# A change to a kernel

A Trainium2 kernel in raw Bass. Each change is traced through the code before it is run; then its result is given, and at the end why.

## The inputs

The reference program's inputs, by name, type and shape:

~~~text
L0_attn_x: float32 [2, 4096, 512]
L0_attn_Wk: float32 [512, 512]
L0_attn_Wr: float32 [512, 512]
L0_attn_Wo: float32 [512, 512]
L0_attn_time_decay: float32 [512]
L0_attn_time_first: float32 [512]
L0_ffn_gamma1: float32 [512]
L0_ffn_Wq: float32 [512, 512]
L0_ffn_bq: float32 [512]
L0_ffn_Wdown: float32 [512, 64]
L0_ffn_bdown: float32 [64]
L0_ffn_Wup: float32 [64, 1024]
L0_ffn_bup: float32 [1024]
L0_ffn_Wo: float32 [512, 512]
L0_ffn_bo: float32 [512]
L0_ffn_gamma2: float32 [512]
L0_ffn_Wg: float32 [512, 8]
L0_ffn_bg: float32 [8]
L0_ffn_We: float32 [8, 512, 512]
~~~

## The kernel

This version passes the check below. Parts that the changes do not touch are left out, as marked.

~~~python
from contextlib import ExitStack
import numpy as np
import concourse.bass as bass
from concourse import mybir
P = 128
B, L, C = 2, 4096, 512
T = 256
SUB = T // P
NT = B * L // T
CB = C // P
H, HD = 16, 32
LAT = 64
E = 8
G = 32
NJ = T // G
# ... lines 16 to 25 stand in the diff
F32, F16, I32 = mybir.dt.float32, mybir.dt.float16, mybir.dt.int32
RMAX = bass.bass_isa.ReduceOp.max
class Tile:
    def __init__(self, n, par, chunk):
# ... lines 30 to 34 left out
class Steps:
    def __init__(self, sem, unit=1, **counts):
        self.sem, self.unit, self.first, self.total = sem, unit, {}, 0
        for step, count in counts.items():
            self.first[step] = (self.total, count)
            self.total += count
    def done(self, tile, step, k=-1):
        first, count = self.first[step]
        assert k < count
        k = k % count
        return self.sem, tile.n * (self.total * self.unit) + (first + k + 1) * self.unit
# ... lines 46 to 48 left out
IX = {name: n for n, name in enumerate(FIRST)}
BQ, BD, BU = 8, 9, 10
O_, C_, Q_, K_ = 8, 9, 10, 11
# ... lines 52 to 64 left out
ATT_USES = ([("T", 0), ("T", 1), ("D", 0), ("Q", 0), ("Q", 1), ("K", 0), ("K", 1), ("V", 0), ("V", 1),
# ... lines 66 to 68 left out
ATT_RING = 4
ATT_BANK = {use: n % ATT_RING for n, use in enumerate(ATT_USES)}
TURNED_M = ATT_BANK["M", 7]
def att_before(use):
# ... lines 73 to 76 left out
    for m in range(len(ATT_USES) - 1, -1, -1):
        if ATT_BANK[ATT_USES[m]] == ATT_BANK[use]:
            return ATT_USES[m], True
PE_ORDER = [
    ("mix_turn", 0), ("moe", 0), ("moe", 1), ("att_turn", 0), ("mix_k", 0), ("att_latent", 0), ("att_q", 0),
    ("moe", 2), ("att_up", 0), ("mix_v", 0), ("moe", 3), ("moe", 4), ("moe", 5), ("att_max", 0), ("att_max", 1),
    ("att_max", 2), ("att_max", 3), ("moe", 6), ("att_m", 0), ("moe", 7), ("moe", 8), ("att_scores", 0),
    ("att_scores", 1), ("moe", 9), ("att_probs", 0), ("att_scores", 2), ("att_probs", 1), ("att_scores", 3),
    ("att_probs", 2), ("att_scores", 4), ("moe", 10), ("att_probs", 3), ("att_scores", 5), ("att_probs", 4),
    ("moe", 11), ("att_scores", 6), ("att_probs", 5), ("att_scores", 7), ("att_probs", 6), ("att_probs", 7),
    ("moe", 12), ("moe", 13), ("att_project", 0), ("moe", 14), ("moe", 15), ("att_turn2", 0), ("mix_project", 0),
    ("att_gate", 0),
# ... lines 89 to 95 stand in the diff
    ("att_probs", 3), ("att_probs", 4), ("mix_sum", 1), ("mix_value", 1), ("moe", 10), ("att_probs", 5), ("moe", 11),
    ("att_probs", 6), ("att_probs", 7), ("att_back", 0), ("mix_scan", 1), ("mix_rec", 2), ("moe", 12), ("moe", 13),
    ("att_project", 0), ("mix_rec", 3), ("mix_gate", 1), ("moe", 14), ("mix_split", 1), ("pre_stats", 0), ("moe", 15),
    ("pre_norm", 0), ("att_turn2", 0), ("mix_project", 0),
# ... lines 100 to 106 stand in the diff
    ("att_back", 0), ("moe", 12), ("moe", 13), ("moe", 14), ("moe", 15), ("att_square", 0), ("mix_num", 1),
    ("att_norm2", 0), ("mix_split", 1), ("att_turn2", 0), ("pre_norm", 0),
# ... lines 109 to 115 stand in the diff
]
def build(nc, x, wk, wr, wo1, decay, first, gamma1, wq, bq, wdown, bdown, wup, bup, wo2, bo, gamma2,
          wg, bg, we, ident_in, kmask_in, qmask_in, out):
    with ExitStack() as ctx:
        def sb(name, shape, dt=F32):
            return ctx.enter_context(nc.sbuf_tensor(name, shape, dt))
        def sem(name):
            return ctx.enter_context(nc.semaphore(name))
        ctx.enter_context(nc.allow_non_contiguous_dma(reason="short columns of constants"))
        bank = [ctx.enter_context(nc.psum_tensor(f"bank{n}", [P, 512], F32)) for n in range(8)]
        moe_bank, mix_bank, att_bank = bank[0:2], bank[2:4], bank[4:8]
        w16 = {name: sb(f"w_{name}", [P, 2, CB, C], F16) for name in BIG}
        w16["d"] = sb("w_d", [P, 2, CB, 2 * LAT], F16)
        w16["g"] = sb("w_g", [P, 2, CB, E], F16)
        w16["u"] = sb("w_u", [P, 2, 2 * C], F16)
        ident = sb("ident", [P, P])
# ... lines 132 to 138 stand in the diff
        scl = sb("scl", [P, NW, CB])
        col = sb("col", [P, 24])
        ee = sb("ee", [P, SUB, E])
        half4 = sb("half4", [P, 2, SUB])
# ... lines 143 to 149 stand in the diff
        k32 = xk[:, :].rearrange("p (b t) -> p b t", b=CB)
        v32 = sb("v32", [P, CB, T])
        xo16 = sb("xo16", [P, 2, CB, T], F16)
        wkv = sb("wkv", [P, 3, HF, T + 1])
        e1, e2, ev, zz = (sb(n, [P, HF, T]) for n in ("e1", "e2", "ev", "zz"))
# ... lines 155 to 158 left out
        x2 = sb("x2", [P, SUB, C])
        hrow = sb("hrow", [P, SUB * C])
        h_rows = hrow[:, :].rearrange("p (s c) -> p s c", s=SUB)
        on = hrow[:, :].rearrange("p (g d) -> p g d", d=HD)
        ht = sb("ht", [P, 1024])
        ht16 = ht[:, :].bitcast(F16).rearrange("p (l b t) -> p l b t", l=2, b=CB)
        ot32 = ht[:, :].rearrange("p (b t) -> p b t", b=CB)
        c32, c16 = sb("c32", [P, T]), sb("c16", [P, T], F16)
        t32 = sb("t32", [P, 2, T])
# ... lines 168 to 176 stand in the diff
        var2, rs2, nb2 = sb("var2", [P, 2, SUB]), sb("rs2", [P, 2, SUB]), sb("nb2", [P, 2, SUB])
        ve3, rs3 = sb("ve3", [P, SUB]), sb("rs3", [P, SUB])
        msq = sb("msq", [P, SUB])
        gl, gmx, gsum = sb("gl", [P, SUB, E]), sb("gmx", [P, SUB]), sb("gsum", [P, SUB])
        gates = sb("gates", [P, SUB, E])
        h2t = sb("h2t", [P, 2, CB, T], F16)
        acc = sb("acc", [P, SUB, C])
        def grouped(split16, half_):
            return split16[:, half_, :, :].rearrange("p b t -> p (b t)").rearrange("p (g b j) -> p g b j", g=G, b=CB)
# ... lines 186 to 189 left out
        for name, after in zip(BIG[2:], BIG[3:]):
# ... lines 191 to 212 left out
        x_in = Steps(sem("x_in"), 16, x=1)
        res_in = Steps(sem("res_in"), 16, x=1)
        stack_in = Steps(sem("stack_in"), 16, qk=16)
        m_in = Steps(sem("m_in"), 16, m=2)
        stored = Steps(sem("stored"), 16, out=1)
        mix_pe = Steps(sem("mix_pe"), T=2, K=2, V=2, O=2)
        mix_act = Steps(sem("mix_act"), x_hi=2, k=2, v=2, ra_0=2, rb_0=2, e1_0=1, e2_0=1, r_0=1, th_0=1, o_hi_0=1,
# ... lines 220 to 223 left out
        pre_dve = Steps(sem("pre_dve"), stats=2, idle=1, aggr=2, shift=1)
        pre_act = Steps(sem("pre_act"), norm=2)
        pre_pool = Steps(sem("pre_pool"), eps=1, rstd=1)
        mix_dve = Steps(sem("mix_dve"), x_lo=2,
# ... lines 228 to 240 stand in the diff
        def mix_reader(use, k):
            return {"T": (mix_dve, "x_lo", k), "K": (mix_act, "k", k), "V": (mix_act, "v", k),
                    "O": (mix_dve, "x1", k)}[use]
# ... lines 244 to 250 stand in the diff
            def iteration(i, par, chunk):
                flat = isinstance(i, int)
                tiles = {}
                if not flat or i + 1 < NT:
# ... lines 255 to 259 left out
                if not flat or 2 <= i:
                    tiles["moe"] = Tile(i - 2, par, chunk - 1)
# ... lines 262 to 283 left out
        def _(sp):
# ... lines 285 to 296 left out
            for f in range(4):
                sp.dma_start(bkcol[f * HD:(f + 1) * HD, :], bup_v[0, f]).then_inc(const_in, 16)
                sp.dma_start(bvcol[f * HD:(f + 1) * HD, :], bup_v[1, f]).then_inc(const_in, 16)
# ... lines 300 to 324 left out
            def att_up(t, _):
                for src, dst, name, first in ((qo16, qs, "q", (0, 1)), (k16, ks, "k", ())):
                    rest = 2 if first else 1
                    for f in range(4):
                        for n in first:
                            if f == 0 and n == 0:
                                sp.wait_ge(*att_act.done(t, name))
                            sp.dma_start(dst[n * HD:(n + 1) * HD, :, f, :],
                                         grouped(src, 0)[f * HD:(f + 1) * HD].rearrange("p g b j -> p g (b j)")).then_inc(stack_in.sem, 16)
                    sp.wait_ge(*att_pool.done(t, f"{name}_lo"))
                    for f in range(4):
                        sp.dma_start(dst[rest * HD:(rest + 1) * HD, :, f, :],
                                     grouped(src, 1)[f * HD:(f + 1) * HD].rearrange("p g b j -> p g (b j)")).then_inc(stack_in.sem, 16)
# ... lines 338 to 348 left out
        def _(pool):
# ... lines 350 to 352 left out
            pool.wait_ge(set_dve, MAXES)
# ... lines 354 to 358 left out
            def pre_stats(t, _):
                pool.wait_ge(*pre_dve.done(t, "aggr"))
                nc.gpsimd.tensor_tensor(ve1[:, :], mv1[:, :, 1], eps_ln[:, :], ALU.add).then_inc(pre_pool.sem, 1)
                pool.wait_ge(*pre_pool.done(t, "eps"))
                nc.gpsimd.tensor_tensor(rs1[:, :], ve1[:, :], half, ALU.pow).then_inc(pre_pool.sem, 1)
            def mix_sum(t, h):
                pool.wait_ge(*mix_dve.done(t, f"zv_{h}"))
                nc.gpsimd.tensor_tensor(zz[:, :, :], wkv[:, 2, :, 0:T], zz[:, :, :], ALU.add).then_inc(mix_pool.sem, 1)
            def mix_num(t, h):
                pool.wait_ge(*mix_dve.done(t, f"a_{h}"))
                nc.gpsimd.tensor_tensor(ev[:, :, :], wkv[:, 1, :, 0:T], ev[:, :, :], ALU.add).then_inc(mix_pool.sem, 1)
            def att_stats(t, _):
                pool.wait_ge(*att_dve.done(t, "var"))
                nc.gpsimd.tensor_tensor(rs2[:, :, :], var2[:, :, :], half4[:, :, :], ALU.pow).then_inc(att_pool.sem, 1)
            def att_rest(t, _):
                for s in range(SUB):
                    pool.wait_ge(*att_act.done(t, "xn", s))
                    nc.gpsimd.tensor_tensor(x2[:, s, :], x2[:, s, :], bo_row[:, :], ALU.add).then_inc(att_pool.sem, 1)
            def lo_half(t, step, dst):
                for b in range(CB):
                    pool.wait_ge(*att_act.done(t, step, 2 * b + 1))
                    nc.gpsimd.tensor_tensor(grouped(dst, 1)[:, :, b, :], t32[:, b % 2, :].rearrange("p (g j) -> p g j", g=G),
                                            grouped(dst, 0)[:, :, b, :], ALU.subtract).then_inc(att_pool.sem, 1)
            def att_q(t, _):
# ... lines 383 to 388 stand in the diff
                pool.wait_ge(*att_pool.done(t, "rms", 0))
                nc.gpsimd.tensor_tensor(rs3[:, :], ve3[:, :], half, ALU.pow).then_inc(att_pool.sem, 1)
            def moe_acc(t, _):
                if t.back(1):
                    pool.wait_ge(*stored.done(t.back(1), "out"))
                else:
                    pool.wait_ge(lo_done, len(SPLITS))
# ... lines 396 to 402 stand in the diff
            act.wait_ge(const_in, 16 * CONSTS)
            nc.scalar.activation(ecol[:, :], wcol[:, :], ACT.Exp).then_inc(set_act, 1)
            def split_block(n):
# ... lines 406 to 413 left out
                nc.scalar.activation(w16_block(name, 0, b), turned(n) if name in TURNED else f32_block(name, b), ACT.Copy,
                                     scale=scl[:, IX[name], b:b + 1]).then_inc(hi_done, 1)
# ... lines 416 to 420 left out
            act.wait_ge(set_dve, SCALES)
# ... lines 422 to 440 left out
            def mix_v(t, _):
# ... lines 442 to 445 left out
            def mix_exp(t, h):
                act.wait_ge(*mix_dve.done(t, f"dd_{h}"))
                for c in range(HF):
                    nc.scalar.activation(e1[:, c, :], e2[:, c, :], ACT.Relu, bias=ecol[:, HF * h + c:HF * h + c + 1]).then_inc(mix_act.sem, 1)
# ... lines 450 to 454 left out
                nc.scalar.activation(e1[:, :, :], e1[:, :, :], ACT.Exp, scale=-1.0).then_inc(mix_act.sem, 1)
                act.wait_ge(*mix_act.done(t, f"rb_{h}"))
                nc.scalar.activation(e2[:, :, :], e2[:, :, :], ACT.Exp, scale=-1.0).then_inc(mix_act.sem, 1)
                nc.scalar.activation(zz[:, :, :], zz[:, :, :], ACT.Exp).then_inc(mix_act.sem, 1)
            def mix_num(t, h):
                act.wait_ge(*mix_dve.done(t, f"a_{h}"))
                nc.scalar.activation(e1[:, :, :], v32[:, HF * h:HF * h + HF, :], ACT.Tanh, scale=0.5).then_inc(mix_act.sem, 1)
# ... lines 462 to 465 left out
            def att_norm(t, _):
                act.wait_ge(*att_dve.done(t, "shift"))
                if t.back(1):
                    act.wait_ge(*att_pe.done(t.back(1), "T21"))
                for s in range(SUB):
                    nc.scalar.activation(h_rows[:, s, :], x1[t.par][:, s, :], ACT.Identity, bias=nb2[:, 1, s:s + 1], scale=rs2[:, 1, s:s + 1])\
                        .then_inc(att_act.sem, 1)
            def att_rest(t, _):
                if t.back(1):
                    act.wait_ge(*acc_pool.done(t.back(1), "acc"))
                for s in range(SUB):
                    nc.scalar.activation(x2[:, s, :], x1[t.par][:, s, :], ACT.Identity, bias=nb2[:, 0, s:s + 1], scale=rs2[:, 0, s:s + 1])\
                        .then_inc(att_act.sem, 1)
            def att_turn(t, _):
                for b in range(2):
                    act.wait_ge(*att_pe.done(t, f"T{b}"))
                    nc.scalar.activation(ht16[:, 0, 2 * b:2 * b + 2, :], att_bank[ATT_BANK["T", b]][:, :], ACT.Copy, scale=XS)\
                        .then_inc(att_act.sem, 1)
            def att_latent(t, _):
                act.wait_ge(*att_pe.done(t, "D0"))
                nc.scalar.activation(c32[:, :], att_bank[ATT_BANK["D", 0]][:, 0:T], ACT.Identity, bias=bds[:, 0:1], scale=colof["c"])\
                    .then_inc(att_act.sem, 1)
                act.wait_ge(*att_act.done(t, "c", 0))
                nc.scalar.activation(c16[:, :], c32[:, :], ACT.Copy).then_inc(att_act.sem, 1)
            def att_q(t, _):
                heads(t, "Q", "q", qo16, colof["q"], bqs, "q_lo", None)
            def heads(t, use, step, dst, scale, bias, lo, before):
                for b in range(CB):
                    act.wait_ge(*att_pe.done(t, f"{use}{b // 2}"))
                    if b >= 2:
                        act.wait_ge(*att_pool.done(t, lo, b - 2))
                    elif before:
                        act.wait_ge(*att_pool.done(t, before, b + 2))
                    nc.scalar.activation(t32[:, b % 2, :], att_bank[ATT_BANK[use, b // 2]][:, (b % 2) * T:(b % 2) * T + T],
                                         ACT.Identity, bias=bias[:, b:b + 1], scale=scale).then_inc(att_act.sem, 1)
                    act.wait_ge(*att_act.done(t, step, 2 * b))
                    nc.scalar.activation(grouped(dst, 0)[:, :, b, :], t32[:, b % 2, :].rearrange("p (g j) -> p g j", g=G), ACT.Copy)\
                        .then_inc(att_act.sem, 1)
            def att_up(t, _):
                heads(t, "K", "k", k16, colof["kk"], bks, "k_lo", "q_lo")
                if t.back(1):
                    act.wait_ge(*att_dve.done(t.back(1), "ot_lo"))
# ... lines 508 to 525 stand in the diff
                    act.wait_ge(*att_dve.done(t, "x2", s))
                    nc.scalar.activation(h_rows[:, s, :], x2[:, s, :], ACT.Square, scale=float(C) ** -0.5,
                                         accum_out=msq[:, s:s + 1]).then_inc(att_act.sem, 1)
            def att_norm2(t, _):
                act.wait_ge(*att_pool.done(t, "rms"))
                for s in range(SUB):
                    nc.scalar.activation(h_rows[:, s, :], x2[:, s, :], ACT.Copy, scale=rs3[:, s:s + 1]).then_inc(att_act.sem, 1)
            def att_turn2(t, _):
# ... lines 534 to 537 left out
                for b in range(2):
                    act.wait_ge(*att_pe.done(t, f"T2{b}"))
                    nc.scalar.activation(h2t[:, 0, 2 * b:2 * b + 2, :], att_bank[ATT_BANK["T2", b]][:, :], ACT.Copy, scale=XS)\
                        .then_inc(att_act.sem, 1)
            def moe_gate(t, _):
                act.wait_ge(*gate_dve.done(t, "gsub"))
                nc.scalar.activation(gl[:, :, :], gl[:, :, :], ACT.Exp).then_inc(gate_act.sem, 1)
# ... lines 545 to 551 stand in the diff
            count = [0]
            def link(ins):
                count[0] += 1
                ins.then_inc(set_dve, 1)
                dve.wait_ge(set_dve, count[0])
            def mark(ins):
                count[0] += 1
                ins.then_inc(set_dve, 1)
            V = nc.vector
# ... lines 561 to 566 stand in the diff
            link(V.memset(carry[1][:, 1:3, :], 0.0))
            assert count[0] == MAX_DONE
            def largest(name):
                dve.wait_ge(weight_in[name], 16 * len(home[name]))
                b = 0
                for part in home[name]:
                    mark(V.tensor_reduce(mx[:, IX[name], b:b + part.shape[1]], part, AX, ALU.max, apply_absolute_value=True))
# ... lines 574 to 609 left out
            def p(n):
                n = IX[n] if isinstance(n, str) else n
                return pw2[:, n:n + 1]
            def i_(n):
                return inv[:, n:n + 1]
            def scale_weights(names):
# ... lines 616 to 618 left out
                for name in names:
                    if name in GAMMA_OF:
                        mark(V.tensor_tensor(scl[:, IX[name], :], scl[:, IX[name], :], gam[:, GAMMA_OF[name], :], ALU.mult))
            scale_weights(FIRST)
            def product(dst, a, b, factor):
                mark(V.tensor_scalar(dst, a, b, factor, ALU.mult, ALU.mult))
            def times(dst, a, factor):
                mark(V.tensor_scalar(dst, a, factor, None, ALU.mult))
            times(colof["k"], p("k"), 2.0 ** -25)
            times(colof["v"], p("r"), 2.0 ** -25)
            product(colof["o"], p(O_), p("o1"), 2.0 ** -28)
            times(colof["o_hi"], i_(O_), 2.0 ** 13)
# ... lines 631 to 639 stand in the diff
            times(colof["t2"], i_(K_), 2.0 ** 11)
            times(colof["t3"], i_(C_), 2.0 ** 14)
            dve.wait_ge(set_dve, count[0])
# ... lines 643 to 648 stand in the diff
            assert count[0] == SCALES, count[0]
            def split_block(n):
                name, b = SPLITS[n]
                dve.wait_ge(hi_done, n + 1)
                V.scalar_tensor_tensor(out=w16_block(name, 1, b), in0=turned(n) if name in TURNED else f32_block(name, b),
                                       scalar=scl[:, IX[name], b:b + 1], in1=w16_block(name, 0, b),
                                       op0=ALU.mult, op1=ALU.subtract).then_inc(lo_done, 1)
# ... lines 656 to 677 left out
            def lo(out_, in_, scale, hi):
                return V.scalar_tensor_tensor(out=out_, in0=in_, scalar=scale, in1=hi, op0=ALU.mult, op1=ALU.subtract)
            def pre_stats(t, _):
# ... lines 681 to 687 left out
            def pre_norm(t, _):
                dve.wait_ge(*pre_pool.done(t, "rstd"))
                V.scalar_tensor_tensor(out=nb1[:, :], in0=mv1[:, :, 0], scalar=-1.0, in1=rs1[:, :], op0=ALU.mult, op1=ALU.mult)\
                    .then_inc(pre_dve.sem, 1)
            def mix_turn(t, _):
                for b in range(2):
                    dve.wait_ge(*mix_act.done(t, "x_hi", b))
                    lo(xo16[:, 1, 2 * b:2 * b + 2, :], mix_bank[b][:, :], XS, xo16[:, 0, 2 * b:2 * b + 2, :]).then_inc(mix_dve.sem, 1)
            def mix_decay(t, h):
                V.tensor_copy(wkv[:, :, :, 0], carry[t.par][:, :, HF * h:HF * h + HF]).then_inc(mix_dve.sem, 1)
# ... lines 698 to 711 left out
            def mix_sum(t, h):
# ... lines 713 to 721 left out
            def mix_scan(t, h):
# ... lines 723 to 725 left out
                V.tensor_copy(carry[t.par][:, :, HF * h:HF * h + HF], wkv[:, :, :, T]).then_inc(mix_dve.sem, 1)
# ... lines 727 to 730 left out
            def mix_gate(t, h):
                dve.wait_ge(*mix_pool.done(t, f"num_{h}"))
                dve.wait_ge(*mix_dve.done(t, f"rec_{h}"))
                V.tensor_tensor(ev[:, :, :], ev[:, :, :], zz[:, :, :], ALU.mult).then_inc(mix_dve.sem, 1)
                dve.wait_ge(*mix_dve.done(t, f"y_{h}"))
                dve.wait_ge(*mix_act.done(t, f"th_{h}"))
                V.scalar_tensor_tensor(out=ev[:, :, :], in0=e1[:, :, :], scalar=1.0, in1=ev[:, :, :],
                                       op0=ALU.add, op1=ALU.mult).then_inc(mix_dve.sem, 1)
# ... lines 739 to 742 left out
            def mix_project(t, _):
                dve.wait_ge(*res_in.done(t, "x"))
                for s in range(SUB):
                    dve.wait_ge(*mix_pe.done(t, "O", s))
                    V.scalar_tensor_tensor(out=x1[t.par][:, s, :], in0=mix_bank[s][:, :], scalar=colof["o"],
                                           in1=x1[t.par][:, s, :], op0=ALU.mult, op1=ALU.add).then_inc(mix_dve.sem, 1)
            def att_stats(t, _):
# ... lines 750 to 758 left out
                V.tensor_scalar(var2[:, 0, :], mv2[:, :, 1], LN_EPS, None, ALU.add).then_inc(att_dve.sem, 1)
                V.tensor_scalar(var2[:, 1, :], mv2[:, :, 1], 1.0 + RMS_EPS, LN_EPS * RMS_EPS, ALU.mult, ALU.add).then_inc(att_dve.sem, 1)
            def att_norm(t, _):
                dve.wait_ge(*att_pool.done(t, "rstd"))
# ... lines 763 to 765 left out
            def att_turn(t, _):
                for b in range(2):
                    dve.wait_ge(*att_act.done(t, "h_hi", b))
                    lo(ht16[:, 1, 2 * b:2 * b + 2, :], att_bank[ATT_BANK["T", b]][:, :], XS, ht16[:, 0, 2 * b:2 * b + 2, :])\
                        .then_inc(att_dve.sem, 1)
            def att_latent(t, _):
                dve.wait_ge(*att_act.done(t, "c"))
                V.tensor_tensor(c16[LAT:2 * LAT, :], c32[LAT:2 * LAT, :], c16[LAT:2 * LAT, :], ALU.subtract).then_inc(att_dve.sem, 1)
            def att_stack(t, _):
                dve.wait_ge(*att_act.done(t, "k"))
                for f in range(4):
                    for n in (0, 2):
                        V.tensor_copy(ks[n * HD:(n + 1) * HD, :, f, :],
# ... lines 779 to 785 stand in the diff
                    V.tensor_reduce(mcol[:, 4 * k:4 * k + 4], att_bank[ATT_BANK["M", k]][:, :].rearrange("p (g x) -> p g x", g=4),
                                    AX, ALU.max).then_inc(att_dve.sem, 1)
            def att_m(t, _):
                turned_m = att_bank[TURNED_M][0:G, 0:P]
                dve.wait_ge(*att_pe.done(t, "MT0"))
                V.tensor_scalar(m16[:, 0, :], turned_m, -2.0 ** -14, None, ALU.mult).then_inc(att_dve.sem, 1)
# ... lines 792 to 809 stand in the diff
                    dve.wait_ge(*att_pe.done(t, f"O{s}"))
                    dve.wait_ge(*att_pool.done(t, "xb", s))
                    V.scalar_tensor_tensor(out=x2[:, s, :], in0=att_bank[ATT_BANK["O", s]][:, :], scalar=colof["x2"],
                                           in1=x2[:, s, :], op0=ALU.mult, op1=ALU.add).then_inc(att_dve.sem, 1)
            def att_turn2(t, _):
                for b in range(2):
                    dve.wait_ge(*att_act.done(t, "h2_hi", b))
                    lo(h2t[:, 1, 2 * b:2 * b + 2, :], att_bank[ATT_BANK["T2", b]][:, :], XS, h2t[:, 0, 2 * b:2 * b + 2, :])\
                        .then_inc(att_dve.sem, 1)
            def moe_gate(t, _):
                def bcast(a):
                    return a[:, :].unsqueeze(2).to_broadcast([P, SUB, E])
                dve.wait_ge(*att_pe.done(t, "G0"))
                V.scalar_tensor_tensor(out=gl[:, :, :].rearrange("p s e -> p (s e)"), in0=att_bank[ATT_BANK["G", 0]][:, 0:SUB * E],
                                       scalar=colof["g"], in1=bg_row[:, :, :].rearrange("p s e -> p (s e)"),
                                       op0=ALU.mult, op1=ALU.add).then_inc(gate_dve.sem, 1)
                dve.wait_ge(*gate_dve.done(t, "gl"))
                V.tensor_reduce(gmx[:, :], gl[:, :, :], AX, ALU.max).then_inc(gate_dve.sem, 1)
                dve.wait_ge(*gate_dve.done(t, "gmax"))
                V.tensor_tensor(gl[:, :, :], gl[:, :, :], bcast(gmx), ALU.subtract).then_inc(gate_dve.sem, 1)
                dve.wait_ge(*gate_act.done(t, "ge"))
                V.tensor_reduce(gsum[:, :], gl[:, :, :], AX, ALU.add).then_inc(gate_dve.sem, 1)
# ... lines 832 to 834 left out
                V.tensor_tensor(gl[:, :, :], gl[:, :, :], bcast(gmx), ALU.mult).then_inc(gate_dve.sem, 1)
                dve.wait_ge(*gate_dve.done(t, "gmul"))
                V.tensor_tensor(gates[:, :, :], gl[:, :, :], ee[:, :, :], ALU.mult).then_inc(gate_dve.sem, 1)
            def moe(t, u):
# ... lines 839 to 842 left out
                if u >= SUB:
                    dve.wait_ge(*moe_dve.done(t, "u", u - SUB))
                dve.wait_ge(*moe_pe.done(t, "u", u))
                V.scalar_tensor_tensor(out=acc[:, s, :], in0=moe_bank[u % 2][:, :], scalar=gates[:, s, e:e + 1],
# ... lines 847 to 853 stand in the diff
        @block.tensor
        def _(pe):
            PASSES = ((0, 0), (1, 0), (0, 1))
            def product(dst, blocks):
                last = len(blocks) * len(PASSES) - 1
                n = 0
                for left, right in blocks:
                    for a, b in PASSES:
                        ins = nc.tensor.matmul(dst, left(a), right(b), start=(n == 0), stop=(n == last))
                        n += 1
                return ins
            def split_block(n):
# ... lines 866 to 870 left out
                for r in range(CB):
                    ins = nc.tensor.transpose(turned(n)[:, r * P:(r + 1) * P], f32_block(name, r)[:, b * P:(b + 1) * P], ident[:, :])
                ins.then_inc(turn_done, 1)
# ... lines 874 to 880 left out
            def turn(rows_, banks, steps, sem_, waits):
                for b in range(2):
                    waits(b)
                    for c in range(2):
                        for s in range(SUB):
                            ins = nc.tensor.transpose(banks[b][:, c * T + s * P:c * T + (s + 1) * P],
                                                      rows_[:, s, (2 * b + c) * P:(2 * b + c + 1) * P], ident[:, :])
                    ins.then_inc(sem_, 1)
# ... lines 889 to 911 left out
            def mix_in(t, use, name):
                for b in range(2):
                    mix_free(t, use, b)
                    for c in range(2):
                        ins = channel(mix_bank[b][:, c * T:(c + 1) * T], name, 2 * b + c, xo16)
# ... lines 917 to 922 left out
            def mix_v(t, _):
# ... lines 924 to 931 left out
            def att_turn(t, _):
                pe.wait_ge(*att_act.done(t, "h"))
                turn(h_rows, [att_bank[ATT_BANK["T", b]] for b in range(2)], att_pe, att_pe.sem, lambda b: att_free(t, "T", b))
            def att_latent(t, _):
# ... lines 936 to 939 left out
                channel(att_bank[ATT_BANK["D", 0]][:, 0:T], "d", 0, ht16).then_inc(att_pe.sem, 1)
            def att_q(t, _):
                for b in range(2):
                    att_free(t, "Q", b)
                    for c in range(2):
                        ins = channel(att_bank[ATT_BANK["Q", b]][:, c * T:(c + 1) * T], "q", 2 * b + c, ht16)
                    ins.then_inc(att_pe.sem, 1)
            def att_up(t, _):
                pe.wait_ge(*att_dve.done(t, "c_lo"))
                for n, use in enumerate("KV"):
                    for b in range(2):
                        att_free(t, use, b)
                        for c in range(2):
                            blk = n * CB + 2 * b + c
                            for a in range(2):
                                ins = nc.tensor.matmul(att_bank[ATT_BANK[use, b]][:, c * T:(c + 1) * T],
                                                       w16["u"][:, a, blk * P:(blk + 1) * P], c16[:, :], start=(a == 0), stop=(a == 1))
                        ins.then_inc(att_pe.sem, 1)
            def group(stacked, n_rows, g):
                return stacked[0:n_rows, g, :, :].rearrange("p f x -> p (f x)")
            def att_max(t, n):
# ... lines 961 to 965 left out
                for k in range(2 * n, 2 * n + 2):
                    att_free(t, "M", k)
                    for n in range(4):
                        ins = nc.tensor.matmul(att_bank[ATT_BANK["M", k]][:, n * P:(n + 1) * P],
                                               group(qs, SCAN_ROWS, 4 * k + n), group(ks, SCAN_ROWS, 4 * k + n), start=True, stop=True)
                    ins.then_inc(att_pe.sem, 1)
            def att_m(t, _):
                pe.wait_ge(*att_dve.done(t, "smax"))
                nc.tensor.transpose(att_bank[TURNED_M][0:G, 0:P], mcol[:, :], ident[:, :]).then_inc(att_pe.sem, 1)
            def att_scores(t, k):
                if k == 0:
                    pe.wait_ge(*m_in.done(t, "m"))
                att_free(t, "S", k)
                for n in range(4):
                    ins = nc.tensor.matmul(att_bank[ATT_BANK["S", k]][:, n * P:(n + 1) * P],
                                           group(ks, SCAN_ROWS + 2, 4 * k + n), group(qs, SCAN_ROWS + 2, 4 * k + n), start=True, stop=True)
# ... lines 982 to 993 stand in the diff
                for s in range(SUB):
                    att_free(t, "O", s)
                    token(att_bank[ATT_BANK["O", s]][:, :], "o2", s, qo16).then_inc(att_pe.sem, 1)
            def att_turn2(t, _):
                pe.wait_ge(*att_act.done(t, "h2"))
                turn(h_rows, [att_bank[ATT_BANK["T2", b]] for b in range(2)], att_pe, att_pe.sem, lambda b: att_free(t, "T2", b))
            def att_gate(t, _):
                pe.wait_ge(*att_dve.done(t, "h2_lo"))
                att_free(t, "G", 0)
                for s in range(SUB):
                    ins = token(att_bank[ATT_BANK["G", 0]][:, s * E:(s + 1) * E], "g", s, h2t)
                ins.then_inc(att_pe.sem, 1)
            def moe(t, u):
# ... lines 1007 to 1012 left out
                token(moe_bank[u % 2][:, :], f"e{u // SUB}", u % SUB, h2t).then_inc(moe_pe.sem, 1)
            pipeline(pe, PE_ORDER, {"mix_turn": mix_turn, "mix_k": mix_k, "mix_v": mix_v, "mix_project": mix_project,
                          "att_turn": att_turn, "att_latent": att_latent, "att_q": att_q, "att_up": att_up, "att_max": att_max, "att_m": att_m, "att_scores": att_scores, "att_probs": att_probs,
# ... lines 1016 to 1024 stand in the diff
    j = np.arange(H * T) % NJ
    same = (j[None, :] == np.arange(NJ)[:, None]).astype(np.float16)
    km = same * np.float16(2.0 ** 15)
    qm = (1 - same) * np.float16(-65504.0)
    km = np.concatenate([km, np.full((2, H * T), 2.0 ** 14, np.float16)])
    return np.ascontiguousarray(km), np.ascontiguousarray(qm)
_INS = ["attn_x", "attn_Wk", "attn_Wr", "attn_Wo", "attn_time_decay", "attn_time_first", "ffn_gamma1",
        "ffn_Wq", "ffn_bq", "ffn_Wdown", "ffn_bdown", "ffn_Wup", "ffn_bup", "ffn_Wo", "ffn_bo",
        "ffn_gamma2", "ffn_Wg", "ffn_bg", "ffn_We"]
# ... lines 1034 to 1040 stand in the diff
    args = [nc.dram_tensor(n, a.shape, mybir.dt.from_np(a.dtype), kind="ExternalInput").ap() for n, a in arrays.items()]
    out = nc.dram_tensor("result", (B, L, C), F32, kind="ExternalOutput").ap()
    build(nc, *args, out)
    r = run_bass_kernel_spmd(nc, [arrays], core_ids=[0])
    return r.results[0]["result"]
~~~

## The check

Each version is built for the chip and then run in the instruction-level simulator with its race detector on. The run must end, and the outputs must be finite and agree with the reference within bounds. A version can fail by a data race, a semaphore race, a deadlock, NaN or inf, wrong values, a read of memory that it has not written, or a refusal by the build. The simulator fills memory that was never written with NaN and refuses most reads of bytes that still belong to an earlier tile.

## Change 1, to the kernel above

~~~diff
--- before.py
+++ after.py
@@ -16,10 +16,13 @@
 HF = CB // 2
 F = H // CB
 XS = 2048.0
+PS = 4096.0
+OT = 8.0
 NEG_INF = -1e38
 ZMAX = 64.0
 LN_EPS, RMS_EPS = 1e-5, 1e-6
 SCAN_ROWS = 3 * HD + NJ
+VW = 2 * HD + 1
 ALU = mybir.AluOpType
 ACT = mybir.ActivationFunctionType
 AX = mybir.AxisListType.X
@@ -89,7 +92,7 @@
 ]
 DVE_ORDER = [
     ("att_stats", 0), ("att_norm", 0), ("mix_turn", 0), ("moe_gate", 0), ("att_turn", 0), ("moe", 0), ("moe", 1),
-    ("att_latent", 0), ("moe", 2), ("mix_decay", 0), ("att_stack", 0), ("att_vt", 0), ("moe", 3), ("mix_sum", 0),
+    ("att_latent", 0), ("moe", 2), ("mix_decay", 0), ("att_stack", 0), ("att_vt", 0), ("att_vlo", 0), ("moe", 3), ("mix_sum", 0),
     ("moe", 4), ("mix_value", 0), ("att_max", 0), ("att_max", 1), ("att_max", 2), ("att_max", 3), ("moe", 5),
     ("att_m", 0), ("moe", 6), ("mix_scan", 0), ("mix_rec", 0), ("moe", 7), ("mix_rec", 1), ("mix_gate", 0),
     ("moe", 8), ("att_probs", 0), ("mix_split", 0), ("att_probs", 1), ("mix_decay", 1), ("att_probs", 2), ("moe", 9),
@@ -100,7 +103,7 @@
 ]
 ACT_ORDER = [
     ("mix_turn", 0), ("att_norm", 0), ("moe_gate", 0), ("moe", 0), ("att_turn", 0), ("moe", 1), ("mix_k", 0),
-    ("moe", 2), ("moe", 3), ("att_latent", 0), ("att_q", 0), ("att_up", 0), ("mix_v", 0), ("mix_exp", 0), ("moe", 4),
+    ("moe", 2), ("moe", 3), ("att_latent", 0), ("att_q", 0), ("att_up", 0), ("att_vt", 0), ("mix_v", 0), ("mix_exp", 0), ("moe", 4),
     ("moe", 5), ("moe", 6), ("moe", 7), ("att_rest", 0), ("att_scores", 0), ("att_scores", 1), ("moe", 8),
     ("mix_num", 0), ("mix_split", 0), ("moe", 9), ("att_scores", 2), ("att_scores", 3), ("att_scores", 4),
     ("mix_exp", 1), ("att_scores", 5), ("moe", 10), ("att_scores", 6), ("att_scores", 7), ("moe", 11),
@@ -109,7 +112,7 @@
 ]
 POOL_ORDER = [
     ("att_stats", 0), ("moe_acc", 0), ("att_q", 0), ("att_up", 0), ("mix_sum", 0), ("mix_num", 0), ("mix_sum", 1),
-    ("att_rest", 0), ("mix_num", 1), ("att_square", 0), ("moe", 15), ("pre_stats", 0),
+    ("att_rest", 0), ("att_scores", 0), ("att_scores", 1), ("att_scores", 2), ("att_scores", 3), ("att_scores", 4), ("att_scores", 5), ("att_scores", 6), ("att_scores", 7), ("mix_num", 1), ("att_square", 0), ("moe", 15), ("pre_stats", 0),
 ]
 SP_ORDER = [
     ("mix_k", 0), ("att_up", 0), ("att_m", 0), ("pre_load", 0), ("moe_store", 0),
@@ -132,7 +135,7 @@
         wcol, ecol, ucol = sb("wcol", [P, CB]), sb("ecol", [P, CB]), sb("ucol", [P, CB])
         gam = sb("gam", [P, 2, CB])
         bqcol, bkcol, bvcol, bdcol = sb("bqcol", [P, CB]), sb("bkcol", [P, CB]), sb("bvcol", [P, CB]), sb("bdcol", [P, 1])
-        bqs, bks, bds = sb("bqs", [P, CB]), sb("bks", [P, CB]), sb("bds", [P, 1])
+        bqs, bks, bvs, bds = sb("bqs", [P, CB]), sb("bks", [P, CB]), sb("bvs", [P, CB]), sb("bds", [P, 1])
         bo_row, bg_row = sb("bo_row", [P, C]), sb("bg_row", [P, SUB, E])
         mx = sb("mx", [P, NW, CB])
         bound, pw2, inv = sb("bound", [P, NW + 4]), sb("pw2", [P, NW]), sb("inv", [P, NW])
@@ -143,7 +146,7 @@
         half = half4[:, 0, :]
         eps_ln, eps_rms, idle = sb("eps_ln", [P, SUB]), sb("eps_rms", [P, SUB]), sb("idle", [P, 1])
         ones4 = sb("ones4", [P, CB])
-        names = ["k", "v", "o", "o_hi", "c", "q", "kk", "vv", "soft", "ot_hi", "x2", "g", "t0", "t1", "t2", "t3", "t4"]
+        names = ["k", "v", "o", "o_hi", "c", "q", "kk", "soft", "x2", "g", "t0", "t1", "t2", "t3", "t4"]
         colof = {name: col[:, n:n + 1] for n, name in enumerate(names)}
         xk = sb("xk", [P, 1024])
         xk_rows = xk[:, :].rearrange("p (s c) -> p s c", s=SUB)
@@ -168,9 +171,12 @@
         qo16 = sb("qo16", [P, 2, CB, T], F16)
         k16 = sb("k16", [P, 2, CB, T], F16)
         va32 = ht[:, :].rearrange("p (g b j) -> p g b j", g=G, b=CB)
-        vp = sb("vp", [P, G, HD + 1])
+        vt32 = on
+        vp = sb("vp", [P, G, 2 * HD + 2], F16)
         qs, ks = sb("qs", [P, G, F, CB * NJ], F16), sb("ks", [P, G, F, CB * NJ], F16)
         pr = sb("pr", [P, 2, 4 * P])
+        pr16 = sb("pr16", [P, 2, 2, 4 * P], F16)
+        plog = sb("plog", [P, 1])
         mcol, m16 = sb("mcol", [P, G]), sb("m16", [G, 2, P], F16)
         rden = sb("rden", [P, G])
         st2, mv2 = sb("st2", [P, SUB, 6]), sb("mv2", [P, SUB, 2])
@@ -228,13 +234,13 @@
                         **{f"{s}_{h}": c for h in (0, 1) for s, c in wkv_steps}, x1=2)
         mix_pool = Steps(sem("mix_pool"), **{f"{s}_{h}": c for h in (0, 1) for s, c in wkv_pool})
         att_pe = Steps(sem("att_pe"), **{step: 1 for n, k in ATT_USES for step in ([f"{n}{k}"] + ["MT0"] * (f"{n}{k}" == "M7"))})
-        att_act = Steps(sem("att_act"), h=2, h_hi=2, c=2, q=8, k=8, v=4, xn=2, ex=8, ot_hi=2, sq=2,
+        att_act = Steps(sem("att_act"), h=2, h_hi=2, c=2, q=8, k=8, v=4, v_hi=1, xn=2, ex=16, ot_hi=2, sq=2,
                         h2=2, h2_hi=2)
         att_dve = Steps(sem("att_dve"), stats=2, idle=1, aggr=2, var=2, shift=2, h_lo=2, c_lo=1, stack=8,
-                        vt=1, smax=8, m_hi=1, m_lo=1, norm=16, ot=1, ot_lo=2, x2=2, h2_lo=2)
+                        vt=1, v_lo=1, smax=8, m_hi=1, m_lo=1, norm=24, ot=1, ot_lo=2, x2=2, h2_lo=2)
         gate_dve = Steps(sem("gate_dve"), gl=1, gmax=1, gsub=1, gsum=1, grec=1, gmul=1, gates=1)
         gate_act = Steps(sem("gate_act"), ge=1)
-        att_pool = Steps(sem("att_pool"), rstd=1, q_lo=4, k_lo=4, xb=2, rms=2)
+        att_pool = Steps(sem("att_pool"), rstd=1, q_lo=4, k_lo=4, xb=2, p_lo=8, rms=2)
         acc_pool = Steps(sem("acc_pool"), acc=2)
         moe_pe = Steps(sem("moe_pe"), u=2 * E)
         moe_dve = Steps(sem("moe_dve"), u=2 * E)
@@ -244,7 +250,7 @@
         def att_reader(use, k):
             return {"T": (att_dve, "h_lo", k), "D": (att_act, "c", 0), "Q": (att_act, "q", 4 * k + 2),
                     "K": (att_act, "k", 4 * k + 2), "V": (att_act, "v", 2 * k + 1),
-                    "M": (att_dve, "m_lo", 0) if k == 7 else (att_dve, "smax", k), "S": (att_act, "ex", k), "PV": (att_dve, "norm", 2 * k + 1),
+                    "M": (att_dve, "m_lo", 0) if k == 7 else (att_dve, "smax", k), "S": (att_act, "ex", 2 * k + 1), "PV": (att_dve, "norm", 3 * k + 1),
                     "O": (att_dve, "x2", k), "T2": (att_dve, "h2_lo", k),
                     "G": (gate_dve, "gl", 0)}[use]
         def pipeline(eng, order, steps, split=None, between=None):
@@ -383,6 +389,11 @@
                 lo_half(t, "q", qo16)
             def att_up(t, _):
                 lo_half(t, "k", k16)
+            def att_scores(t, k):
+                pool.wait_ge(*att_act.done(t, "ex", 2 * k + 1))
+                if k >= 2:
+                    pool.wait_ge(*att_pe.done(t, f"PV{k - 2}"))
+                nc.gpsimd.tensor_tensor(pr16[:, 1, k % 2, :], pr[:, k % 2, :], pr16[:, 0, k % 2, :], ALU.subtract).then_inc(att_pool.sem, 1)
             def att_square(t, _):
                 pool.wait_ge(*att_act.done(t, "sq"))
                 nc.gpsimd.tensor_tensor(ve3[:, :], msq[:, :], eps_rms[:, :], ALU.add).then_inc(att_pool.sem, 1)
@@ -396,7 +407,7 @@
                 for s in range(SUB):
                     nc.gpsimd.tensor_tensor(acc[:, s, :], x1[t.par][:, s, :], x2[:, s, :], ALU.add).then_inc(acc_pool.sem, 1)
             pipeline(pool, POOL_ORDER, {"pre_stats": pre_stats, "mix_sum": mix_sum, "mix_num": mix_num, "att_stats": att_stats,
-                            "att_rest": att_rest, "att_q": att_q, "att_up": att_up, "att_square": att_square,
+                            "att_rest": att_rest, "att_q": att_q, "att_up": att_up, "att_scores": att_scores, "att_square": att_square,
                             "moe_acc": moe_acc}, split)
         @block.scalar
         def _(act):
@@ -508,18 +519,23 @@
                 for b in range(CB):
                     act.wait_ge(*att_pe.done(t, f"V{b // 2}"))
                     nc.scalar.activation(va32[:, :, b, :], att_bank[ATT_BANK["V", b // 2]][:, (b % 2) * T:(b % 2) * T + T]
-                                         .rearrange("p (g j) -> p g j", g=G), ACT.Identity, bias=bvcol[:, b:b + 1], scale=colof["vv"])\
+                                         .rearrange("p (g j) -> p g j", g=G), ACT.Identity, bias=bvs[:, b:b + 1], scale=colof["kk"])\
                         .then_inc(att_act.sem, 1)
             def att_scores(t, k):
                 act.wait_ge(*att_pe.done(t, f"S{k}"))
                 if k >= 2:
                     act.wait_ge(*att_pe.done(t, f"PV{k - 2}"))
-                nc.scalar.activation(pr[:, k % 2, :], att_bank[ATT_BANK["S", k]][:, :], ACT.Exp, scale=colof["soft"])\
+                nc.scalar.activation(pr[:, k % 2, :], att_bank[ATT_BANK["S", k]][:, :], ACT.Exp, bias=plog[:, 0:1], scale=colof["soft"])\
                     .then_inc(att_act.sem, 1)
+                nc.scalar.activation(pr16[:, 0, k % 2, :], att_bank[ATT_BANK["S", k]][:, :], ACT.Exp, bias=plog[:, 0:1], scale=colof["soft"])\
+                    .then_inc(att_act.sem, 1)
+            def att_vt(t, _):
+                act.wait_ge(*att_dve.done(t, "vt"))
+                nc.scalar.activation(vp[:, :, 0:HD], vt32, ACT.Copy).then_inc(att_act.sem, 1)
             def att_back(t, _):
                 act.wait_ge(*att_dve.done(t, "ot"))
                 for h in range(2):
-                    nc.scalar.activation(qo16[:, 0, HF * h:HF * h + HF, :], ot32[:, HF * h:HF * h + HF, :], ACT.Copy, scale=colof["ot_hi"])\
+                    nc.scalar.activation(qo16[:, 0, HF * h:HF * h + HF, :], ot32[:, HF * h:HF * h + HF, :], ACT.Copy, scale=OT)\
                         .then_inc(att_act.sem, 1)
             def att_square(t, _):
                 for s in range(SUB):
@@ -545,7 +561,7 @@
             pipeline(act, ACT_ORDER, {"pre_norm": pre_norm, "att_norm": att_norm, "att_rest": att_rest, "att_norm2": att_norm2, "mix_turn": mix_turn, "mix_k": mix_k, "mix_v": mix_v, "mix_exp": mix_exp,
                            "mix_num": mix_num, "mix_split": mix_split, "att_turn": att_turn,
                            "att_latent": att_latent, "att_q": att_q, "att_up": att_up,
-                           "att_scores": att_scores, "att_back": att_back, "att_square": att_square,
+                           "att_scores": att_scores, "att_vt": att_vt, "att_back": att_back, "att_square": att_square,
                            "att_turn2": att_turn2, "moe_gate": moe_gate}, split)
         @block.vector
         def _(dve):
@@ -561,6 +577,7 @@
             mark(V.memset(mx[:, :, :], 0.0))
             mark(V.memset(ones4[:, :], 1.0))
             mark(V.memset(vp[:, :, HD], 1.0))
+            mark(V.memset(plog[:, :], float(np.log(PS))))
             mark(V.memset(carry[0][:, 0, :], NEG_INF))
             mark(V.memset(carry[1][:, 0, :], NEG_INF))
             mark(V.memset(carry[0][:, 1:3, :], 0.0))
@@ -631,9 +648,7 @@
             product(colof["c"], i_(C_), p("d"), 2.0 ** -11)
             product(colof["q"], i_(Q_), p("q"), 2.0 ** -14)
             product(colof["t0"], p(C_), p("u"), 2.0 ** -17)
-            product(colof["vv"], p(C_), p("u"), 2.0 ** -28)
             product(colof["soft"], p(Q_), p(K_), 2.0 ** -22 * float(HD) ** -0.5)
-            times(colof["ot_hi"], i_(K_), 2.0 ** 14)
             product(colof["x2"], p(K_), p("o2"), 2.0 ** -28)
             times(colof["g"], p("g"), 2.0 ** -25)
             times(colof["t1"], i_(Q_), 2.0 ** 11)
@@ -643,6 +658,7 @@
             mark(V.tensor_tensor(colof["kk"], colof["t0"], i_(K_), ALU.mult))
             mark(V.tensor_scalar(bqs[:, :], bqcol[:, :], colof["t1"], None, ALU.mult))
             mark(V.tensor_scalar(bks[:, :], bkcol[:, :], colof["t2"], None, ALU.mult))
+            mark(V.tensor_scalar(bvs[:, :], bvcol[:, :], colof["t2"], None, ALU.mult))
             mark(V.tensor_scalar(bds[:, :], bdcol[:, :], colof["t3"], None, ALU.mult))
             dve.wait_ge(set_act, 1)
             link(V.tensor_scalar(wcol[:, :], ecol[:, :], -1.0, None, ALU.mult))
@@ -779,7 +795,10 @@
                                       grouped(k16, 0)[f * HD:(f + 1) * HD].rearrange("p g b j -> p g (b j)")).then_inc(att_dve.sem, 1)
             def att_vt(t, _):
                 dve.wait_ge(*att_act.done(t, "v"))
-                V.transpose(vp[:, :, 0:HD], va32[:, :, :, :].rearrange("p g b j -> p g (b j)")).then_inc(att_dve.sem, 1)
+                V.transpose(vt32, va32[:, :, :, :].rearrange("p g b j -> p g (b j)")).then_inc(att_dve.sem, 1)
+            def att_vlo(t, _):
+                dve.wait_ge(*att_act.done(t, "v_hi"))
+                V.tensor_tensor(vp[:, :, HD + 1:2 * HD + 1], vt32, vp[:, :, 0:HD], ALU.subtract).then_inc(att_dve.sem, 1)
             def att_max(t, n):
                 for k in range(2 * n, 2 * n + 2):
                     dve.wait_ge(*att_pe.done(t, f"M{k}"))
@@ -792,18 +811,19 @@
                 dve.wait_ge(*att_dve.done(t, "m_hi"))
                 lo(m16[:, 1, :], turned_m, -2.0 ** -14, m16[:, 0, :]).then_inc(att_dve.sem, 1)
             def att_probs(t, k):
-                pv = att_bank[ATT_BANK["PV", k]][:, 0:4 * (HD + 1)].rearrange("p (g d) -> p g d", g=4)
+                pv = att_bank[ATT_BANK["PV", k]][:, 0:4 * VW].rearrange("p (g d) -> p g d", g=4)
+                og = on[:, 4 * k:4 * k + 4, :]
                 dve.wait_ge(*att_pe.done(t, f"PV{k}"))
                 V.reciprocal(rden[:, 4 * k:4 * k + 4], pv[:, :, HD]).then_inc(att_dve.sem, 1)
-                dve.wait_ge(*att_dve.done(t, "norm", 2 * k))
-                V.tensor_tensor(on[:, 4 * k:4 * k + 4, :], pv[:, :, 0:HD],
-                                rden[:, 4 * k:4 * k + 4].unsqueeze(2).to_broadcast([P, 4, HD]), ALU.mult).then_inc(att_dve.sem, 1)
+                V.tensor_tensor(og, pv[:, :, 0:HD], pv[:, :, HD + 1:VW], ALU.add).then_inc(att_dve.sem, 1)
+                dve.wait_ge(*att_dve.done(t, "norm", 3 * k + 1))
+                V.tensor_tensor(og, og, rden[:, 4 * k:4 * k + 4].unsqueeze(2).to_broadcast([P, 4, HD]), ALU.mult).then_inc(att_dve.sem, 1)
             def att_back(t, _):
                 dve.wait_ge(*att_dve.done(t, "norm"))
                 V.transpose(ot32.rearrange("p b (g j) -> p g b j", g=G), on[:, :, :].rearrange("p g (b j) -> p g b j", b=CB)).then_inc(att_dve.sem, 1)
                 for h in range(2):
                     dve.wait_ge(*att_act.done(t, "ot_hi", h))
-                    lo(qo16[:, 1, HF * h:HF * h + HF, :], ot32[:, HF * h:HF * h + HF, :], colof["ot_hi"],
+                    lo(qo16[:, 1, HF * h:HF * h + HF, :], ot32[:, HF * h:HF * h + HF, :], OT,
                        qo16[:, 0, HF * h:HF * h + HF, :]).then_inc(att_dve.sem, 1)
             def att_project(t, _):
                 for s in range(SUB):
@@ -847,7 +867,7 @@
                                        in1=acc[:, s, :], op0=ALU.mult, op1=ALU.add).then_inc(moe_dve.sem, 1)
             pipeline(dve, DVE_ORDER, {"pre_stats": pre_stats, "pre_norm": pre_norm, "mix_turn": mix_turn, "mix_decay": mix_decay, "mix_sum": mix_sum, "mix_value": mix_value, "mix_scan": mix_scan, "mix_rec": mix_rec, "mix_gate": mix_gate, "mix_split": mix_split,
                            "mix_project": mix_project, "att_stats": att_stats, "att_norm": att_norm,
-                           "att_turn": att_turn, "att_latent": att_latent, "att_stack": att_stack, "att_vt": att_vt, "att_max": att_max,
+                           "att_turn": att_turn, "att_latent": att_latent, "att_stack": att_stack, "att_vt": att_vt, "att_vlo": att_vlo, "att_max": att_max,
                            "att_m": att_m, "att_probs": att_probs, "att_back": att_back,
                            "att_project": att_project, "att_turn2": att_turn2,
                            "moe_gate": moe_gate, "moe": moe}, split)
@@ -982,12 +1002,14 @@
                 ins.then_inc(att_pe.sem, 1)
             def att_probs(t, k):
                 if k == 0:
-                    pe.wait_ge(*att_dve.done(t, "vt"))
+                    pe.wait_ge(*att_dve.done(t, "v_lo"))
                 att_free(t, "PV", k)
-                pe.wait_ge(*att_act.done(t, "ex", k))
+                pe.wait_ge(*att_pool.done(t, "p_lo", k))
                 for n in range(4):
-                    ins = nc.tensor.matmul(att_bank[ATT_BANK["PV", k]][:, n * (HD + 1):(n + 1) * (HD + 1)],
-                                           pr[:, k % 2, n * P:(n + 1) * P], vp[:, 4 * k + n, :], start=True, stop=True)
+                    pv = att_bank[ATT_BANK["PV", k]][:, n * VW:(n + 1) * VW]
+                    nc.tensor.matmul(pv, pr16[:, 0, k % 2, n * P:(n + 1) * P], vp[:, 4 * k + n, 0:VW], start=True, stop=False)
+                    ins = nc.tensor.matmul(pv[:, 0:HD + 1], pr16[:, 1, k % 2, n * P:(n + 1) * P], vp[:, 4 * k + n, 0:HD + 1],
+                                           start=False, stop=True)
                 ins.then_inc(att_pe.sem, 1)
             def att_project(t, _):
                 pe.wait_ge(*att_dve.done(t, "ot_lo"))
@@ -1016,9 +1038,9 @@
                           "att_project": att_project, "att_turn2": att_turn2,
                           "att_gate": att_gate, "moe": moe}, split)
 CONSTS = 1 + 5 + 8 + 2 + 1 + SUB
-MAX_DONE = 7
+MAX_DONE = 8
 MAXES = MAX_DONE + 5 + 7 + 3 + 1
-SCALES = MAXES + 10 + 8 + 3 + 12 + 3 + 4 + 1
+SCALES = MAXES + 10 + 8 + 3 + 12 + 3 + 4
 EXPERT_MAXES = SCALES + E + 1 + E + 1
 SET_DVE = EXPERT_MAXES + 3 + 2 * E + SUB
 def masks():
@@ -1034,7 +1056,7 @@
 def kernel(**inputs):
     import concourse.bacc as bacc
     from concourse.bass_utils import run_bass_kernel_spmd
-    nc = bacc.Bacc("TRN2", target_bir_lowering=False, num_devices=1)
+    nc = bacc.Bacc("TRN2", target_bir_lowering=False, num_devices=1, dynamic_dma_scratch_size=2048)
     arrays = {f"in_{n}": np.ascontiguousarray(inputs[f"L0_{n}"]) for n in _INS}
     arrays["in_ident"] = np.eye(P, dtype=np.float32)
     arrays["in_kmask"], arrays["in_qmask"] = masks()
~~~

### Trace

1. Hunks in order.
 - Constants `PS`, `OT`, `VW = 65` are added.
 - DVE_ORDER gains `att_vlo` after `att_vt`.
 - ACT_ORDER gains `att_vt` after `att_up`.
 - POOL_ORDER gains `att_scores` 0 to 7, between `att_rest` and `mix_num` 1.
 - `bvs` is new. Names `vv` and `ot_hi` leave `col`.
 - `vt32 = on` (bytes of `hrow`). `vp` becomes F16 [P, 32, 66]. `pr16` and `plog` are new.
 - Step counts: `v_hi=1`, `ex=16`, `v_lo=1`, `norm=24`, `p_lo=8`. Readers of S and PV move to `2k+1` and `3k+1`.
 - Pool computes `pr16` low. ACT writes `pr` and `pr16` high, then `vp` high. `ot_hi` takes scale `OT`.
 - Setup: memset `plog`, two column products removed, `bvs` added.
 - DVE: `att_vt` into `vt32`, `att_vlo`, and a three-instruction `att_probs`.
 - PE: two F16 matmuls per group, waiting on `v_lo` and `p_lo`.
 - `MAX_DONE` 8, `SCALES` without its `+ 1`, DMA scratch 2048.

2. Setup counts. The memsets are mx, ones4, vp, plog and four of carry, which makes 8 and equals `MAX_DONE`. After the maxima the list loses `vv` and `ot_hi` and gains `bvs`: minus 1, matching the dropped `+ 1`. ACT waits for `SCALES`, so `plog`, `bvs` and the ones column of `vp` are written before ACT uses them or passes anything on to PE.

3. Scaling. Is V still scaled as the output product expects? `kk` is `p(C) p(u) 2^-17 i(K)`, the old `vv` times `2^11 i(K)`. `bvs` uses `t2 = i(K) 2^11`, the same factor. `OT = 8` lifts this to `2^14 i(K)`, the old `ot_hi` scale, and `x2` keeps its `2^-28`. The factor 4096 in the probabilities also enters the ones column, so it divides out. These agree.

4. `vt32` shares `hrow`. Does its write meet PE's read of `h_rows`? `att_vt` waits for `v`, which waits for V in PSUM, which follows the turns on PE. ACT reads `vt32` before `v_hi`; `att_vlo` waits for `v_hi`; `og` is written later on DVE. The rewrite of `vp` for the next tile comes after `ot_lo` of the previous tile in ACT's `att_up`, hence after every PV. No race.

5. `pr` and `pr16` slots. For k = 2, ACT waits for `PV0`; PV0 waited for `p_lo` 0, after Pool read `pr[:, 0, :]`. Pool also waits for `PV0` before it writes the low half. For k = 7, slot 1 waits for `PV5`. For k = 0 of the next tile, ACT has already passed the previous `ot_lo`. Ordered.

6. PSUM bits. In bank PV, group n = 0 uses columns 0 to 64, n = 3 columns 195 to 259, inside 512. Each `start=True` clears the bank's bits, but the earlier group already has both matmuls, so nothing is lost. The second matmul adds onto columns 0 to 32 whose bits its own first matmul set. `vp` column 65 is outside the read `0:VW`.

7. `norm` counts. Reciprocal is index 3k, the add 3k+1, the multiply 3k+2. The multiply waits for 3k+1. For k = 7 the last index is 23, and the PV reader index is 22. The two PSUM reads end at 3k+1. Consistent.

8. Operands of the new add: `V.tensor_tensor(og, pv[:, :, 0:HD], pv[:, :, HD+1:VW], ALU.add)`. Both tensor inputs lie in PSUM. The Trainium skill's PSUM page says a VectorE instruction may take at most one tensor input from PSUM, and that with two the second reads as zeros with no error reported. The p·v_lo term would be lost, about one part in 2^12 of the attention output. Whether the build refuses it is not stated. This is a real fault, either H or F.

9. Now the order on Pool. Can Pool reach `att_scores` 0 in time? Its order is `... mix_sum 0, mix_num 0, mix_sum 1, att_rest, att_scores 0 ...`. Pool's `mix_sum(t, 1)` first does `pool.wait_ge(*mix_dve.done(t, "zv_1"))`. Before this change Pool had nothing in the chain of PV, so it could sit there freely.

10. Who raises `mix_dve` to `zv_1`? DVE does, in its h = 1 steps. The DVE order is `moe 8, att_probs 0, mix_split 0, att_probs 1, mix_decay 1, att_probs 2, moe 9, att_probs 3, att_probs 4, mix_sum 1`. The body that increments `zv` is left out, but the earliest h = 1 step is `mix_decay` 1, and it already stands behind `att_probs` 0 and 1.

11. What does DVE's `att_probs` 0 need? `dve.wait_ge(*att_pe.done(t, "PV0"))`. PE's `att_probs` 0 now has `pe.wait_ge(*att_pool.done(t, "p_lo", k))` with k = 0. `p_lo` 0 comes from Pool's `att_scores` 0, which sits behind `mix_sum` 1. The circle is Pool `mix_sum` 1 → DVE h = 1 → DVE `att_probs` 0 → PE PV0 → Pool `att_scores` 0 → Pool `mix_sum` 1.

12. Could a different tile break the circle? An iteration holds a mixing tile and an attention tile together once the pipeline is filled, and each engine walks its own list. The value of `zv_1` belongs to this iteration's mixing tile, and its DVE steps are behind `att_probs` 0 of this iteration. Neither can be satisfied by an earlier iteration, because `done` adds `tile.n` times the total.

13. ACT confirms it: `att_scores` 0 and 1 run, `att_scores` 2 waits for `PV0`, and `mix_exp` 1, with the exponential of `zz` for h = 1, is listed after `att_scores` 4. That is a second circle through the same Pool step.

14. Space: `vp` stays at 4224 bytes per partition, `pr16` adds 4096, and the smaller scratch gives back 14336 if the parameter sizes that carveout. No total can be formed.

15. Weighing. The circle of steps 9 to 13 is met on every schedule, in the first iteration with both a mixing and an attention tile, before any output of attention exists. The double PSUM input would come first only if the build rejects it, which no line or page shows. The forecast is that the run stops with Pool, DVE, PE and ACT waiting on one another.

Verdict before the run: it deadlocks (chance of passing: 3 in 100).

### Result

The version was refused by the build.

~~~text
AssertionError: tensor_tensor: in0 and in1 cannot both be in PSUM; an instruction reads at most one non-scalar input from PSUM (copy one to SBUF first)
  line 868, in _: pipeline(dve, DVE_ORDER, {"pre_stats": pre_stats, "pre_norm": pre_norm, "mix_turn": mix_turn, "mix_decay": mix_decay, "mix_sum": mix_sum, "mix_value": mix_value, "mix_scan": mix_scan, "mix_rec": mix_rec, "mix_gate": mix_gate, "mix_split": mix_split,
  line 280, in pipeline: iteration(i, i % 2, i // 2)
  line 273, in iteration: steps[name](tiles[stage_name], k)
  line 818, in att_probs: V.tensor_tensor(og, pv[:, :, 0:HD], pv[:, :, HD + 1:VW], ALU.add).then_inc(att_dve.sem, 1)
~~~

## Trying a fix

Step 8 found it: line 818 hands `tensor_tensor` two slices of `pv`, both in PSUM. One slice must reach SBUF first; a copy into `og` needs no extra tile. The circle of steps 9 to 11, hidden by the refusal, is cured by moving Pool's `mix_sum` 1 behind `att_scores` 4.

~~~diff
--- before.py
+++ after.py
@@ -112,6 +112,6 @@
 ]
 POOL_ORDER = [
-    ("att_stats", 0), ("moe_acc", 0), ("att_q", 0), ("att_up", 0), ("mix_sum", 0), ("mix_num", 0), ("mix_sum", 1),
-    ("att_rest", 0), ("att_scores", 0), ("att_scores", 1), ("att_scores", 2), ("att_scores", 3), ("att_scores", 4), ("att_scores", 5), ("att_scores", 6), ("att_scores", 7), ("mix_num", 1), ("att_square", 0), ("moe", 15), ("pre_stats", 0),
+    ("att_stats", 0), ("moe_acc", 0), ("att_q", 0), ("att_up", 0), ("mix_sum", 0), ("mix_num", 0),
+    ("att_rest", 0), ("att_scores", 0), ("att_scores", 1), ("att_scores", 2), ("att_scores", 3), ("att_scores", 4), ("mix_sum", 1), ("att_scores", 5), ("att_scores", 6), ("att_scores", 7), ("mix_num", 1), ("att_square", 0), ("moe", 15), ("pre_stats", 0),
 ]
 SP_ORDER = [
@@ -238,5 +238,5 @@
                         h2=2, h2_hi=2)
         att_dve = Steps(sem("att_dve"), stats=2, idle=1, aggr=2, var=2, shift=2, h_lo=2, c_lo=1, stack=8,
-                        vt=1, v_lo=1, smax=8, m_hi=1, m_lo=1, norm=24, ot=1, ot_lo=2, x2=2, h2_lo=2)
+                        vt=1, v_lo=1, smax=8, m_hi=1, m_lo=1, norm=32, ot=1, ot_lo=2, x2=2, h2_lo=2)
         gate_dve = Steps(sem("gate_dve"), gl=1, gmax=1, gsub=1, gsum=1, grec=1, gmul=1, gates=1)
         gate_act = Steps(sem("gate_act"), ge=1)
@@ -251,5 +251,5 @@
             return {"T": (att_dve, "h_lo", k), "D": (att_act, "c", 0), "Q": (att_act, "q", 4 * k + 2),
                     "K": (att_act, "k", 4 * k + 2), "V": (att_act, "v", 2 * k + 1),
-                    "M": (att_dve, "m_lo", 0) if k == 7 else (att_dve, "smax", k), "S": (att_act, "ex", 2 * k + 1), "PV": (att_dve, "norm", 3 * k + 1),
+                    "M": (att_dve, "m_lo", 0) if k == 7 else (att_dve, "smax", k), "S": (att_act, "ex", 2 * k + 1), "PV": (att_dve, "norm", 4 * k + 2),
                     "O": (att_dve, "x2", k), "T2": (att_dve, "h2_lo", k),
                     "G": (gate_dve, "gl", 0)}[use]
@@ -816,6 +816,8 @@
                 dve.wait_ge(*att_pe.done(t, f"PV{k}"))
                 V.reciprocal(rden[:, 4 * k:4 * k + 4], pv[:, :, HD]).then_inc(att_dve.sem, 1)
-                V.tensor_tensor(og, pv[:, :, 0:HD], pv[:, :, HD + 1:VW], ALU.add).then_inc(att_dve.sem, 1)
-                dve.wait_ge(*att_dve.done(t, "norm", 3 * k + 1))
+                V.tensor_copy(og, pv[:, :, HD + 1:VW]).then_inc(att_dve.sem, 1)
+                dve.wait_ge(*att_dve.done(t, "norm", 4 * k + 1))
+                V.tensor_tensor(og, pv[:, :, 0:HD], og, ALU.add).then_inc(att_dve.sem, 1)
+                dve.wait_ge(*att_dve.done(t, "norm", 4 * k + 2))
                 V.tensor_tensor(og, og, rden[:, 4 * k:4 * k + 4].unsqueeze(2).to_broadcast([P, 4, HD]), ALU.mult).then_inc(att_dve.sem, 1)
             def att_back(t, _):
~~~

The add now has one PSUM input. Four increments per k make `norm` 32, and the bank is freed at 4k+2, after its last read. Pool supplies `p_lo` 0 to 4 before it waits for `zv_1`, and DVE and ACT need no more to get there. The risks are a wait in a left-out line, such as one in `mix_decay` that ACT's new `att_vt` delays, and the two-matmul PSUM group. They weigh less than the evidence for the order. Chance of passing: 80 in 100.

The patched version passed the check.

The run confirms both edits together; neither was tested alone, so the circle was never seen in a run. The patch cures the fault, though it was not run on a chip. The forecast's "DVE and ACT need no more to get there" rests on left-out bodies. It adds one VectorE instruction per k, before the bank's release. A third matmul could have added the `v_lo` product into columns 0 to 31.

## Why change 1 failed

A VectorE instruction takes at most one tensor input from PSUM; the Trainium skill's PSUM page gives the limit, and the builder asserts it. Before the change, the multiply in `att_probs` paired its PSUM slice with `rden`, in SBUF.

The second rule: an engine obeys its list in order, so a step that feeds a wait must not stand behind that wait. Before, `PV0` waited on ACT's `ex`, not on Pool's `p_lo`.

On a chip. The build refuses this version, so no program exists and nothing reaches a chip.

The trace in hindsight. Step 8 found the exact line and both PSUM inputs, but left the effect as "either H or F". Step 15 then ranked the deadlock first because "The double PSUM input would come first only if the build rejects it". A static operand limit, readable from two `pv` slices, can be checked when the instruction is created; a wait cycle needs a finished program. A refusal by the build therefore comes before the cycle; the printed code does not show that this builder makes the assertion.

The cycle of steps 9 to 12 follows from the printed orders, though the body that raises `zv_1` is left out; no run met it. The patched version does not have it: its Pool list places `("mix_sum", 1)` after `("att_scores", 4)`, so `p_lo` 0 to 4 no longer wait behind it, as DVE's `att_probs` 0 to 4 before `mix_sum` 1 require. Step 13's "second circle" rests on an unprinted link from ACT's `zz` to `zv_1`, so it was not shown.

Step 9 is also wrong to say that Pool had nothing in the chain of PV before the change: its `q_lo` and `k_lo` already fed the stacked operands of the scores. They stand before `("mix_sum", 1)` in its list, so they close no cycle and the conclusion of steps 9 to 12 is unaffected.

To carry over. When a change gives a VectorE instruction two tensor inputs, check the memory of both: at most one may lie in PSUM, and this builder asserts that for `tensor_tensor`. Rank such a build refusal ahead of a deadlock that only a run can meet.
